# A change to a kernel

A Trainium2 kernel in raw Bass. Each change is traced through the code before it is run; then its result is given, and at the end why.

## The inputs

From the reference program:

~~~python
kernel_name = 'mk_seq_preln_d1_jaxref_r8_e61fa3'
~~~

The reference program's inputs, by name, type and shape:

~~~text
L0_attn_chunk: float32 [16, 512, 128]
L0_attn_Wq: float32 [128, 128]
L0_attn_bq: float32 [128]
L0_attn_Wk: float32 [128, 128]
L0_attn_bk: float32 [128]
L0_attn_Wv: float32 [128, 128]
L0_attn_bv: float32 [128]
L0_attn_Wo: float32 [128, 128]
L0_attn_bo: float32 [128]
L0_ffn_gate_w: float32 [8, 128]
L0_ffn_gate_b: float32 [8]
L0_ffn_w1: float32 [8, 256, 128]
L0_ffn_b1: float32 [8, 256]
L0_ffn_w3: float32 [8, 256, 128]
L0_ffn_b3: float32 [8, 256]
L0_ffn_w2: float32 [8, 128, 128]
L0_ffn_b2: float32 [8, 128]
L0_ffn_sw1: float32 [256, 128]
L0_ffn_sb1: float32 [256]
L0_ffn_sw3: float32 [256, 128]
L0_ffn_sb3: float32 [256]
L0_ffn_sw2: float32 [128, 128]
L0_ffn_sb2: float32 [128]
~~~

## The kernel

This version passes the check below.

~~~python
from contextlib import ExitStack
import concourse.bass as bass
from concourse import mybir
F32 = mybir.dt.float32
F32R = mybir.dt.float32r
ACT = mybir.ActivationFunctionType
ALU = mybir.AluOpType
AX_X = mybir.AxisListType.X
P = 128
D = 128
TOK = 512
CH = TOK // P
NR = 8
NE = NR + 1
LIMIT = 7.0
LN_EPS = 1e-5
DEN_EPS = 1e-6
ROUTE_STEPS = 19
LN_STEPS = 4
E_EXP = 6
BIG = 1e30
C_BUP, C_BQ, C_BK, C_BV, C_SB2, N_COL = 0, 4 * NE, 4 * NE + 1, 4 * NE + 2, 4 * NE + 3, 4 * NE + 4
def block_kernel(nc, x_in, w_up, w_down, attn_w, cols, rows, gate_w, b2rows, out):
    NB = x_in.shape[0] // TOK
    x_b = x_in.rearrange("(b c p) d -> b p c d", c=CH, p=P)
    out_b = out.rearrange("(b c p) d -> b p c d", c=CH, p=P)
    cw_dram = nc.dram_tensor("cw_dram", [2, NR, TOK], F32, kind="Internal").ap()
    with ExitStack() as ctx:
        def sb(name, shape, dt=F32):
            return ctx.enter_context(nc.sbuf_tensor(name, shape, dt))
        def bank(name):
            return ctx.enter_context(nc.psum_tensor(name, [P, TOK], F32))
        def sem(name):
            return ctx.enter_context(nc.semaphore(name))
        up_f32 = sb("up_f32", [P, NE, 4, P])
        down_f32 = sb("down_f32", [P, NE, D])
        up_hi, up_lo = sb("up_hi", [P, NE, 4, P], F32R), sb("up_lo", [P, NE, 4, P], F32R)
        down_hi, down_lo = sb("down_hi", [P, NE, D], F32R), sb("down_lo", [P, NE, D], F32R)
        attn_sb = sb("attn_sb", [P, 4, P])
        wov = sb("wov", [P, D])
        bvo = sb("bvo", [P, D])
        bv_wide = sb("bv_wide", [P, P])
        col = sb("col", [P, N_COL])
        row = sb("row", [P, D + NR])
        gate_f32 = sb("gate_f32", [P, NR])
        gate_split = sb("gate_split", [P, 2, NR], F32R)
        b2_sb = sb("b2_sb", [NR, D])
        ident = sb("ident", [P, P])
        causal = sb("causal", [P, P])
        rank = sb("rank", [P, NR])
        minus_half = sb("minus_half", [P, CH])
        x_sb = [sb(f"x_sb{i}", [P, CH, D]) for i in range(2)]
        stats1, mv1 = sb("stats1", [P, CH, 6]), sb("mv1", [P, 6, CH])
        stats2, mv2 = sb("stats2", [P, CH, 6]), sb("mv2", [P, 6, CH])
        var1, rstd1, shift1 = sb("var1", [P, CH]), sb("rstd1", [P, CH]), sb("shift1", [P, CH])
        var2, rstd2, shift2 = sb("var2", [P, CH]), sb("rstd2", [P, CH]), sb("shift2", [P, CH])
        xn = sb("xn", [P, CH, D])
        xnT = sb("xnT", [P, TOK])
        q_exp, q_relu, qf = sb("q_exp", [P, TOK]), sb("q_relu", [P, TOK]), sb("qf", [P, TOK])
        k_exp, k_relu, kf = sb("k_exp", [P, TOK]), sb("k_relu", [P, TOK]), sb("kf", [P, TOK])
        v1 = sb("v1", [P, CH, D + 1])
        a_diag = sb("a_diag", [P, CH, P])
        a_off = sb("a_off", [P, 6, P])
        x_bo = sb("x_bo", [P, CH, D])
        den, rden = sb("den", [P, CH]), sb("rden", [P, CH])
        y_sb = [sb(f"y_sb{i}", [P, CH, D]) for i in range(4)]
        yn = sb("yn", [P, CH, D])
        ynT_hi = [sb(f"ynT_hi{i}", [P, TOK], F32R) for i in range(2)]
        ynT_lo = [sb(f"ynT_lo{i}", [P, TOK], F32R) for i in range(2)]
        r_log = sb("r_log", [P, CH, NR])
        r_max, r_lg, r_ex = sb("r_max", [P, CH]), sb("r_lg", [P, CH, NR]), sb("r_ex", [P, CH, NR])
        r_sum, r_inv, r_sc = sb("r_sum", [P, CH]), sb("r_inv", [P, CH]), sb("r_sc", [P, CH, NR])
        r_b, r_m = sb("r_b", [P, CH, NR]), sb("r_m", [P, 2, CH])
        r_eq, r_w = sb("r_eq", [P, 2, CH, NR]), sb("r_w", [P, 2, CH, NR])
        r_f, r_oh = sb("r_f", [P, 2, CH]), sb("r_oh", [P, 2, CH, NR])
        r_b2, r_sel, r_cw = sb("r_b2", [P, CH, NR]), sb("r_sel", [P, CH, NR]), sb("r_cw", [P, CH, NR])
        cwT = [sb(f"cwT{i}", [NR, TOK]) for i in range(2)]
        cw_wide = sb("cw_wide", [P, NR, TOK])
        h3_sb = [[sb(f"h3_sb{i}{h}", [P, TOK]) for h in "gl"] for i in range(2)]
        gate_act = [sb(f"gate_act{i}", [P, TOK]) for i in range(2)]
        lin = [sb(f"lin{i}", [P, TOK]) for i in range(2)]
        glu = [sb(f"glu{i}", [P, TOK]) for i in range(2)]
        glu_w = [sb(f"glu_w{i}", [P, TOK]) for i in range(2)]
        act = [sb(f"act{i}", [P, TOK]) for i in range(2)]
        act_hi = [sb(f"act_hi{i}", [P, TOK], F32R) for i in range(2)]
        act_lo = [sb(f"act_lo{i}", [P, TOK], F32R) for i in range(2)]
        ffT = sb("ffT", [P, TOK])
        o_sb = [sb(f"o_sb{i}", [P, CH, D]) for i in range(2)]
        h_bank = [bank(f"h_bank{k}") for k in range(4)]
        ff_bank = bank("ff_bank")
        misc_bank = bank("misc_bank")
        at_bank = [bank(f"at_bank{k}") for k in range(2)]
        w_loaded = [sem(f"w_loaded{e}") for e in range(NE)]
        c_loaded, aw_loaded = sem("c_loaded"), sem("aw_loaded")
        x_loaded = [sem("x_loaded0"), sem("x_loaded1")]
        o_stored = [sem("o_stored0"), sem("o_stored1")]
        pool_const, dve_const = sem("pool_const"), sem("dve_const")
        w_hi_done, w_lo_done = sem("w_hi_done"), sem("w_lo_done")
        wov_mm, wov_ready = sem("wov_mm"), sem("wov_ready")
        ln1_step, ln2_step, route_step, den_step = (sem("ln1_step"), sem("ln2_step"),
                                                    sem("route_step"), sem("den_step"))
        rstd1_done, rstd2_done = sem("rstd1_done"), sem("rstd2_done")
        xn_ready, t1_done, xnT_ready = sem("xn_ready"), sem("t1_done"), sem("xnT_ready")
        q_mm, k_mm, v_mm = sem("q_mm"), sem("k_mm"), sem("v_mm")
        q_read, k_read = sem("q_read"), sem("k_read")
        qk_ready, v_ready = sem("qk_ready"), sem("v_ready")
        diag_mm, off_mm, off2_mm = sem("diag_mm"), sem("off_mm"), sem("off2_mm")
        diag_ready, off_ready, off2_ready = sem("diag_ready"), sem("off_ready"), sem("off2_ready")
        xbo_ready, num_mm, y_ready = sem("xbo_ready"), sem("num_mm"), sem("y_ready")
        yn_ready, t2_done = sem("yn_ready"), sem("t2_done")
        ynT_hi_ready, ynT_lo_ready = sem("ynT_hi_ready"), sem("ynT_lo_ready")
        gate_mm, lg_ready, ex_ready = sem("gate_mm"), sem("lg_ready"), sem("ex_ready")
        cw_ready, cwT_mm, cwT_ready = sem("cw_ready"), sem("cwT_mm"), sem("cwT_ready")
        h_ready, h3_copied, h_used = sem("h_ready"), sem("h3_copied"), sem("h_used")
        ga_ready, lin_ready, glu_ready = sem("ga_ready"), sem("lin_ready"), sem("glu_ready")
        cw_written, gluw_ready = sem("cw_written"), sem("gluw_ready")
        cw_loaded = [sem(f"cw_loaded{e}") for e in range(NR)]
        act_ready, act_hi_ready, act_lo_ready = sem("act_ready"), sem("act_hi_ready"), sem("act_lo_ready")
        down_done, ff_copied = sem("down_done"), sem("ff_copied")
        ffo_mm, o_ready = sem("ffo_mm"), sem("o_ready")
        OFF = [(0, 1), (0, 2), (0, 3), (2, 3), (1, 2), (1, 3)]
        def walk(eng, body):
            body(-2, 2, -1, False, False, False, True)
            body(-1, 3, -1, False, False, True, True)
            body(0, 0, 0, True, False, True, True)
            with eng.Fori(0, (NB - 4) // 4) as i:
                for j in range(1, 5):
                    body(4 * i + j, j % 4, 2 * i + j // 2, True, True, True, True)
            body(NB - 3, 1, (NB - 3) // 2, True, True, True, True)
            body(NB - 2, 2, (NB - 2) // 2, True, True, True, False)
            body(NB - 1, 3, (NB - 1) // 2, True, True, False, False)
            body(NB, 0, NB // 2, False, True, False, False)
        ROUTE_AT = {(6, 2): 0, (6, 3): 1, (7, 1): 2, (7, 2): 3, (7, 4): 4, (8, 1): 5,
                    (8, 2): 6, (8, 3): 7, (8, 4): 8}
        block = ctx.enter_context(nc.Block())
        @block.sync
        def _(sp):
            sp.dma_start(x_sb[0][:], x_b[0]).then_inc(x_loaded[0], 16)
            sp.dma_start(col[:], cols).then_inc(c_loaded, 16)
            sp.dma_start(attn_sb[:], attn_w).then_inc(aw_loaded, 16)
            sp.dma_start(row[:], rows).then_inc(c_loaded, 16)
            sp.dma_start(gate_f32[:], gate_w).then_inc(c_loaded, 16)
            sp.dma_start(b2_sb[:], b2rows).then_inc(c_loaded, 16)
            sp.dma_start(x_sb[1][:], x_b[1]).then_inc(x_loaded[1], 16)
            for e in range(NE):
                sp.dma_start(up_f32[:, e], w_up[:, e]).then_inc(w_loaded[e], 16)
                sp.dma_start(down_f32[:, e], w_down[:, e]).then_inc(w_loaded[e], 16)
            def body(n, q, h, ff, old, late, early):
                par = q % 2
                if ff:
                    sp.wait_ge(cwT_ready, n + 1)
                    sp.dma_start(cw_dram[par], cwT[par][:]).then_inc(cw_written, 16)
                    sp.wait_ge(cw_written, 16 * n + 16)
                    for e in range(NR):
                        if not (isinstance(n, int) and n == 0):
                            sp.wait_ge(gluw_ready, NR * n - NR + e + 1)
                        sp.dma_start(cw_wide[:, e], cw_dram[par, e:e + 1].broadcast_to([P, TOK])).then_inc(cw_loaded[e], 16)
                if early and not (isinstance(n, int) and (n < -1 or n + 3 >= NB)):
                    sp.wait_ge(xbo_ready, n + 2)
                    sp.wait_ge(xn_ready, n + 2)
                    sp.dma_start(x_sb[1 - par][:], x_b[n + 3]).then_inc(x_loaded[1 - par], 16)
                if old:
                    sp.wait_ge(o_ready, n)
                    sp.dma_start(out_b[n - 1], o_sb[1 - par][:]).then_inc(o_stored[1 - par], 16)
            walk(sp, body)
            for i in range(2):
                sp.wait_ge(o_stored[i], 16 * (NB // 2))
        @block.scalar
        def _(act_e):
            def split_hi(e):
                act_e.wait_ge(w_loaded[e], 32)
                act_e.activation(up_hi[:, e], up_f32[:, e], ACT.Copy).then_inc(w_hi_done, 1)
                act_e.activation(down_hi[:, e], down_f32[:, e], ACT.Copy).then_inc(w_hi_done, 1)
            def normalize(dst, src, rstd, shift, ready):
                for c in range(CH):
                    i = act_e.activation(dst[:, c], src[:, c], ACT.Identity, bias=shift[:, c:c + 1],
                                         scale=rstd[:, c:c + 1])
                i.then_inc(ready, 1)
            act_e.wait_ge(wov_mm, 1)
            act_e.activation(wov[:], at_bank[1][:, 0:D], ACT.Copy).then_inc(wov_ready, 1)
            act_e.activation(bvo[:], at_bank[1][:, D:2 * D], ACT.Copy).then_inc(wov_ready, 1)
            def body(n, q, h, ff, old, late, early):
                par = q % 2
                m = n + 1
                for e in range(NE):
                    u, r = 9 * n + e, (par + e) % 2
                    if ff:
                        act_e.wait_ge(h_ready, 4 * u + 1)
                        act_e.activation(h3_sb[r][0][:], h_bank[0][:], ACT.Identity,
                                         bias=col[:, 4 * e:4 * e + 1]).then_inc(h3_copied, 1)
                    if early and e == 8:
                        act_e.wait_ge(off_mm, m + 2)
                        if late:
                            act_e.wait_ge(num_mm, 2 * m + 2)
                        act_e.activation(a_off[:, 0:4], at_bank[1][:].rearrange("p (k t) -> p k t", t=P),
                                         ACT.Copy).then_inc(off_ready, 1)
                    if late and e == 0:
                        act_e.wait_ge(off2_mm, m + 1)
                        act_e.activation(a_off[:, 4:6], at_bank[0][:, 0:2 * P].rearrange("p (k t) -> p k t", t=P),
                                         ACT.Copy).then_inc(off2_ready, 1)
                    if late and e == 4:
                        act_e.wait_ge(t2_done, m + 1)
                        act_e.activation(ynT_hi[1 - par][:], at_bank[1][:], ACT.Copy).then_inc(ynT_hi_ready, 1)
                    if late and e == 3:
                        act_e.wait_ge(rstd2_done, 2 * m + 2)
                        if not (isinstance(m, int) and m < 1):
                            act_e.wait_ge(t2_done, m)
                        normalize(yn, y_sb[(q + 1) % 4], rstd2, shift2, yn_ready)
                    if early and e == 3:
                        act_e.wait_ge(t1_done, m + 2)
                        if late:
                            act_e.wait_ge(v_mm, m + 1)
                        act_e.activation(xnT[:], at_bank[0][:], ACT.Copy).then_inc(xnT_ready, 1)
                    if ff:
                        act_e.wait_ge(h_ready, 4 * u + 3)
                        act_e.activation(h3_sb[r][1][:], h_bank[2][:], ACT.Identity,
                                         bias=col[:, 4 * e + 2:4 * e + 3]).then_inc(h3_copied, 1)
                    if late and e == 6:
                        act_e.wait_ge(lg_ready, m + 1)
                        act_e.activation(r_ex[:], r_lg[:], ACT.Exp).then_inc(ex_ready, 1)
                    if early and e == 6:
                        act_e.activation(q_exp[:], at_bank[1][:], ACT.Exp,
                                         bias=col[:, C_BQ:C_BQ + 1]).then_inc(q_read, 1)
                        act_e.activation(k_exp[:], at_bank[0][:], ACT.Exp,
                                         bias=col[:, C_BK:C_BK + 1]).then_inc(k_read, 1)
                    if ff and e == 0:
                        act_e.wait_ge(cwT_mm, n + 1)
                        act_e.activation(cwT[par][:], misc_bank[0:NR, :], ACT.Copy).then_inc(cwT_ready, 1)
                    if ff and e > 0 and e != E_EXP or old and e == 0:
                        act_e.wait_ge(act_ready, u)
                        if not (isinstance(u, int) and u < 3):
                            act_e.wait_ge(down_done, u - 2)
                        act_e.activation(act_hi[1 - r][:], act[1 - r][:], ACT.Copy).then_inc(act_hi_ready, 1)
                    if ff:
                        act_e.wait_ge(ga_ready, u + 1)
                        act_e.activation(glu[r][:], gate_act[r][:],
                                         ACT.Gelu_apprx_sigmoid).then_inc(glu_ready, 1)
                    if old and e == 1:
                        act_e.wait_ge(down_done, NE * n)
                        act_e.activation(ffT[:], ff_bank[:], ACT.Identity,
                                         bias=col[:, C_SB2:C_SB2 + 1]).then_inc(ff_copied, 1)
                    if early and e == 0:
                        act_e.wait_ge(rstd1_done, 2 * m + 4)
                        if late:
                            act_e.wait_ge(t1_done, m + 1)
                        normalize(xn, x_sb[par], rstd1, shift1, xn_ready)
                    if early and e == 5:
                        act_e.wait_ge(k_mm, m + 2)
                        if late:
                            act_e.wait_ge(qk_ready, 2 * m + 2)
                        act_e.activation(q_relu[:], at_bank[1][:], ACT.Relu,
                                         bias=col[:, C_BQ:C_BQ + 1]).then_inc(q_read, 1)
                        act_e.activation(k_relu[:], at_bank[0][:], ACT.Relu,
                                         bias=col[:, C_BK:C_BK + 1]).then_inc(k_read, 1)
                    if isinstance(n, int) and n == -1:
                        split_hi(e)
            walk(act_e, body)
        @block.vector
        def _(dve):
            def chunk_bc(small):
                return small.unsqueeze(2).to_broadcast([P, CH, NR])
            def norm_stats(src, stats, mv, var, step, m, used):
                for c in range(CH):
                    i = dve.bn_stats(stats[:, c], src[:, c])
                i.then_inc(step, 1)
                if not (isinstance(m, int) and m < 1):
                    dve.wait_ge(used, 2 * m)
                dve.wait_ge(step, LN_STEPS * m + 1)
                dve.tensor_tensor(mv[:, 0], stats[:, :, 1], stats[:, :, 4], ALU.add)
                dve.tensor_tensor(mv[:, 1], stats[:, :, 1], stats[:, :, 4], ALU.subtract)
                dve.tensor_tensor(mv[:, 2], stats[:, :, 2], stats[:, :, 5], ALU.add).then_inc(step, 1)
                dve.wait_ge(step, LN_STEPS * m + 2)
                dve.tensor_scalar(mv[:, 3], mv[:, 0], -0.5, None, ALU.mult)
                dve.tensor_scalar(mv[:, 5], mv[:, 2], 1.0 / D, LN_EPS, ALU.mult, ALU.add)
                dve.scalar_tensor_tensor(mv[:, 4], mv[:, 1], 0.25, mv[:, 1], ALU.mult, ALU.mult).then_inc(step, 1)
                dve.wait_ge(step, LN_STEPS * m + 3)
                dve.tensor_tensor(var[:], mv[:, 4], mv[:, 5], ALU.add).then_inc(step, 1)
            def routing_scores(m):
                dve.wait_ge(gate_mm, m + 1)
                lg = misc_bank[:, 0:2 * CH * NR].rearrange("p (c k r) -> p c k r", k=2, r=NR)
                dve.tensor_copy(r_lg[:], lg[:, :, 1]).then_inc(route_step, 1)
                dve.wait_ge(route_step, ROUTE_STEPS * m + 1)
                dve.tensor_tensor(r_log[:], lg[:, :, 0], r_lg[:], ALU.add).then_inc(route_step, 1)
                dve.wait_ge(route_step, ROUTE_STEPS * m + 2)
                dve.reduce_max(r_max[:], r_log[:], AX_X).then_inc(route_step, 1)
                dve.wait_ge(route_step, ROUTE_STEPS * m + 3)
                dve.tensor_tensor(r_lg[:], r_log[:], chunk_bc(r_max[:]), ALU.subtract).then_inc(lg_ready, 1)
            def routing_choice(m, piece):
                def after(i):
                    dve.wait_ge(route_step, ROUTE_STEPS * m + i + 2)
                k = 0 if piece < 5 else 1
                src = (r_b, r_b2)[k]
                if piece == 0:
                    dve.wait_ge(ex_ready, m + 1)
                    dve.reduce_sum(r_sum[:], r_ex[:], AX_X).then_inc(route_step, 1)
                    after(2)
                    dve.reciprocal(r_inv[:], r_sum[:]).then_inc(route_step, 1)
                if piece == 1:
                    after(3)
                    dve.tensor_tensor(r_sc[:], r_ex[:], chunk_bc(r_inv[:]), ALU.mult).then_inc(route_step, 1)
                    after(4)
                    dve.tensor_tensor(r_b[:], r_sc[:], row[:, D:D + NR].unsqueeze(1).to_broadcast([P, CH, NR]),
                                      ALU.add).then_inc(route_step, 1)
                if piece in (2, 5):
                    after(5 + 6 * k)
                    dve.reduce_max(r_m[:, k], src[:], AX_X).then_inc(route_step, 1)
                    after(6 + 6 * k)
                    dve.tensor_tensor(r_eq[:, k], src[:], chunk_bc(r_m[:, k]), ALU.is_equal).then_inc(route_step, 1)
                if piece in (3, 6):
                    after(7 + 6 * k)
                    dve.tensor_tensor(r_w[:, k], r_eq[:, k], rank[:].unsqueeze(1).to_broadcast([P, CH, NR]),
                                      ALU.mult).then_inc(route_step, 1)
                    after(8 + 6 * k)
                    dve.reduce_max(r_f[:, k], r_w[:, k], AX_X).then_inc(route_step, 1)
                if piece in (4, 7):
                    after(9 + 6 * k)
                    dve.tensor_tensor(r_oh[:, k], r_w[:, k], chunk_bc(r_f[:, k]), ALU.is_equal).then_inc(route_step, 1)
                    after(10 + 6 * k)
                if piece == 4:
                    dve.scalar_tensor_tensor(r_b2[:], r_oh[:, 0], -BIG, r_b[:], ALU.mult, ALU.add).then_inc(route_step, 1)
                if piece == 7:
                    dve.tensor_tensor(r_sel[:], r_oh[:, 0], r_oh[:, 1], ALU.add).then_inc(route_step, 1)
                if piece == 8:
                    after(ROUTE_STEPS - 2)
                    dve.tensor_tensor(r_cw[:], r_sel[:], r_sc[:], ALU.mult).then_inc(cw_ready, 1)
            def body(n, q, h, ff, old, late, early):
                par = q % 2
                m = n + 1
                ahead = not (isinstance(n, int) and n + 3 >= NB)
                y = y_sb[(q + 1) % 4]
                for e in range(NE):
                    u, r = 9 * n + e, (par + e) % 2
                    def routing(place):
                        if late and (e, place) in ROUTE_AT:
                            routing_choice(m, ROUTE_AT[e, place])
                    if early and e == 8:
                        dve.wait_ge(diag_mm, m + 2)
                        if late:
                            dve.wait_ge(num_mm, 2 * m + 2)
                        dve.tensor_tensor(a_diag[:], at_bank[0][:].rearrange("p (c t) -> p c t", t=P),
                                          causal[:].unsqueeze(1).to_broadcast([P, CH, P]), ALU.mult).then_inc(diag_ready, 1)
                    if old and e == 3:
                        dve.wait_ge(ffo_mm, n)
                        if not (isinstance(n, int) and n < 3):
                            dve.wait_ge(o_stored[1 - par], 16 * (h - (1 if par == 0 else 0)))
                        dve.tensor_tensor(o_sb[1 - par][:], misc_bank[:].rearrange("p (c d) -> p c d", d=D),
                                          y_sb[(q + 3) % 4][:], ALU.add).then_inc(o_ready, 1)
                    if late and e == 1:
                        o = [at_bank[1 - g][:, 0:2 * (D + 1)].rearrange("p (c d) -> p c d", d=D + 1) for g in range(2)]
                        for g in range(2):
                            dve.wait_ge(num_mm, 2 * m + g + 1)
                            i = dve.tensor_scalar(den[:, 2 * g:2 * g + 2], o[g][:, :, D], DEN_EPS, None, ALU.add)
                        i.then_inc(den_step, 1)
                        dve.wait_ge(den_step, 2 * m + 1)
                        dve.reciprocal(rden[:], den[:]).then_inc(den_step, 1)
                        dve.wait_ge(den_step, 2 * m + 2)
                        dve.wait_ge(xbo_ready, m + 1)
                        for c in range(CH):
                            i = dve.scalar_tensor_tensor(y[:, c], o[c // 2][:, c % 2, 0:D], rden[:, c:c + 1], x_bo[:, c],
                                                         ALU.mult, ALU.add)
                        i.then_inc(y_ready, 1)
                    if late and e == 5:
                        routing_scores(m)
                    if ahead and e == 5:
                        dve.wait_ge(x_loaded[1 - par], 16 * (h + 2 + par))
                        norm_stats(x_sb[1 - par], stats1, mv1, var1, ln1_step, m + 2, rstd1_done)
                    if early and e == 6:
                        dve.wait_ge(v_mm, m + 2)
                        if late:
                            dve.wait_ge(num_mm, 2 * m + 2)
                        dve.tensor_tensor(v1[:, :, 0:D], misc_bank[:].rearrange("p (c d) -> p c d", d=D),
                                          bvo[:].unsqueeze(1).to_broadcast([P, CH, D]), ALU.add).then_inc(v_ready, 1)
                    if ff:
                        dve.wait_ge(h3_copied, 2 * u + 1)
                        dve.wait_ge(h_ready, 4 * u + 2)
                        dve.scalar_tensor_tensor(gate_act[r][:], h_bank[1][:], col[:, 4 * e + 1:4 * e + 2],
                                                 h3_sb[r][0][:], ALU.add, ALU.mult).then_inc(h_used, 1)
                    routing(0)
                    if late and e == 4:
                        dve.wait_ge(t2_done, m + 1)
                        dve.wait_ge(ynT_hi_ready, m + 1)
                        dve.tensor_tensor(ynT_lo[1 - par][:], at_bank[1][:], ynT_hi[1 - par][:].bitcast(F32),
                                          ALU.subtract).then_inc(ynT_lo_ready, 1)
                    if ff and e > 0 or old and e == 0:
                        dve.wait_ge(lin_ready, u)
                        if e == 1:
                            dve.wait_ge(glu_ready, u)
                            if not (isinstance(u, int) and u < 3):
                                dve.wait_ge(act_lo_ready, u - 2)
                            src = glu
                        else:
                            dve.wait_ge(gluw_ready, NR * n + (e - 1 if e else 0))
                            src = glu_w
                        dve.scalar_tensor_tensor(act[1 - r][:], lin[1 - r][:], 1.0, src[1 - r][:],
                                                 ALU.add, ALU.mult).then_inc(act_ready, 1)
                    if ff and e == E_EXP:
                        dve.wait_ge(act_ready, u)
                        dve.wait_ge(act_hi_ready, u - 1)
                        if not (isinstance(u, int) and u < 3):
                            dve.wait_ge(down_done, u - 2)
                        dve.tensor_copy(act_hi[1 - r][:], act[1 - r][:]).then_inc(act_hi_ready, 1)
                    routing(1)
                    if ff:
                        dve.wait_ge(h_used, 2 * u + 1)
                        dve.tensor_scalar(gate_act[r][:], gate_act[r][:], LIMIT, None, ALU.min).then_inc(ga_ready, 1)
                    routing(2)
                    if ff:
                        dve.wait_ge(h3_copied, 2 * u + 2)
                        dve.wait_ge(h_ready, 4 * u + 4)
                        dve.scalar_tensor_tensor(lin[r][:], h_bank[3][:], col[:, 4 * e + 3:4 * e + 4],
                                                 h3_sb[r][1][:], ALU.add, ALU.mult).then_inc(h_used, 1)
                    if early and e == 6:
                        dve.wait_ge(q_read, 2 * m + 4)
                        if late:
                            dve.wait_ge(off2_mm, m + 1)
                        dve.scalar_tensor_tensor(qf[:], q_exp[:], 1.0, q_relu[:], ALU.min, ALU.add).then_inc(qk_ready, 1)
                        dve.wait_ge(k_read, 2 * m + 4)
                        dve.scalar_tensor_tensor(kf[:], k_exp[:], 1.0, k_relu[:], ALU.min, ALU.add).then_inc(qk_ready, 1)
                    routing(3)
                    if late and e == 1:
                        dve.wait_ge(y_ready, m + 1)
                        norm_stats(y, stats2, mv2, var2, ln2_step, m, rstd2_done)
                    if ff:
                        dve.wait_ge(h_used, 2 * u + 2)
                        dve.tensor_scalar(lin[r][:], lin[r][:], LIMIT, -LIMIT, ALU.min, ALU.max).then_inc(lin_ready, 1)
                    routing(4)
            dve.wait_ge(x_loaded[0], 16)
            norm_stats(x_sb[0], stats1, mv1, var1, ln1_step, 0, rstd1_done)
            dve.wait_ge(c_loaded, 64)
            dve.tensor_copy(bv_wide[:], col[:, C_BV:C_BV + 1].to_broadcast([P, P])).then_inc(dve_const, 1)
            dve.tensor_copy(gate_split[:, 0], gate_f32[:]).then_inc(dve_const, 1)
            dve.wait_ge(dve_const, 2)
            dve.tensor_tensor(gate_split[:, 1], gate_f32[:], gate_split[:, 0].bitcast(F32), ALU.subtract).then_inc(dve_const, 1)
            dve.wait_ge(pool_const, 7)
            walk(dve, body)
        @block.gpsimd
        def _(pool):
            def ones_where_zero(t, base, pattern, chan, count):
                pool.wait_ge(pool_const, count)
                pool.affine_select(out=t, in_=t, compare_op=ALU.not_equal, fill=1.0, base=base,
                                   pattern=pattern, channel_multiplier=chan).then_inc(pool_const, 1)
            pool.memset(minus_half[:], -0.5).then_inc(pool_const, 1)
            pool.memset(ident[:], 0.0).then_inc(pool_const, 1)
            pool.memset(causal[:], 1.0).then_inc(pool_const, 1)
            pool.memset(v1[:], 1.0).then_inc(pool_const, 1)
            ones_where_zero(ident[:], 0, [[-1, P]], 1, 2)
            pool.iota(rank[:], pattern=[[-1, NR]], base=NR, channel_multiplier=0,
                      allow_small_or_imprecise_dtypes=True).then_inc(pool_const, 1)
            pool.wait_ge(pool_const, 3)
            pool.affine_select(out=causal[:], in_=causal[:], compare_op=ALU.is_ge, fill=0.0, base=0,
                               pattern=[[1, P]], channel_multiplier=-1).then_inc(pool_const, 1)
            def rsqrt(var, mv, rstd, shift, step, m, done, used):
                pool.wait_ge(step, LN_STEPS * (m + 1))
                if not (isinstance(m, int) and m < 1):
                    pool.wait_ge(used, m)
                pool.tensor_tensor(rstd[:], var[:], minus_half[:], ALU.pow).then_inc(done, 1)
                pool.wait_ge(done, 2 * m + 1)
                pool.tensor_tensor(shift[:], mv[:, 3], rstd[:], ALU.mult).then_inc(done, 1)
            def body(n, q, h, ff, old, late, early):
                par = q % 2
                ahead = not (isinstance(n, int) and n + 3 >= NB)
                m = n + 1
                for e in range(NE):
                    u, r = 9 * n + e, (par + e) % 2
                    if ff and e >= 1 and e not in (1, 2, 3, 4, 5, 6, 7, 8):
                        pool.wait_ge(glu_ready, u + 1)
                        pool.wait_ge(cw_loaded[e - 1], 16 * n + 16)
                        pool.tensor_tensor(glu_w[r][:], glu[r][:], cw_wide[:, e - 1], ALU.mult).then_inc(gluw_ready, 1)
                    if late and e == 2:
                        rsqrt(var2, mv2, rstd2, shift2, ln2_step, m, rstd2_done, yn_ready)
                    if isinstance(n, int) and n == -2 and e == 0:
                        rsqrt(var1, mv1, rstd1, shift1, ln1_step, 0, rstd1_done, xn_ready)
                    if ahead and e == 6:
                        rsqrt(var1, mv1, rstd1, shift1, ln1_step, m + 2, rstd1_done, xn_ready)
                    if ff and e > 0 or old and e == 0:
                        pool.wait_ge(act_hi_ready, u)
                        pool.tensor_tensor(act_lo[1 - r][:], act[1 - r][:], act_hi[1 - r][:].bitcast(F32),
                                           ALU.subtract).then_inc(act_lo_ready, 1)
                    if ff and e >= 1 and e in (1, 2, 3, 4, 5, 6, 7, 8):
                        pool.wait_ge(glu_ready, u + 1)
                        pool.wait_ge(cw_loaded[e - 1], 16 * n + 16)
                        pool.tensor_tensor(glu_w[r][:], glu[r][:], cw_wide[:, e - 1], ALU.mult).then_inc(gluw_ready, 1)
                    if early and e == 8:
                        if isinstance(n, int) and n == -2:
                            pool.wait_ge(c_loaded, 64)
                        if late:
                            pool.wait_ge(y_ready, m + 1)
                        pool.tensor_tensor(x_bo[:], x_sb[par][:], row[:, 0:D].unsqueeze(1).to_broadcast([P, CH, D]),
                                           ALU.add).then_inc(xbo_ready, 1)
                    if isinstance(n, int) and n == -1:
                        pool.wait_ge(w_hi_done, 2 * e + 2)
                        pool.tensor_tensor(up_lo[:, e], up_f32[:, e], up_hi[:, e].bitcast(F32), ALU.subtract).then_inc(w_lo_done, 1)
                        pool.tensor_tensor(down_lo[:, e], down_f32[:, e], down_hi[:, e].bitcast(F32), ALU.subtract).then_inc(w_lo_done, 1)
            walk(pool, body)
        @block.tensor
        def _(pe):
            def three(out_ap, w_hi, w_lo, x_hi, x_lo, start=True, stop=True):
                pe.matmul(out_ap, w_hi, x_hi, start=start, stop=False)
                pe.matmul(out_ap, w_hi, x_lo, start=False, stop=False)
                return pe.matmul(out_ap, w_lo, x_hi, start=False, stop=stop)
            def transposes(dst, src):
                for c in range(CH):
                    i = pe.transpose(dst[:, c * P:(c + 1) * P], src(c), ident[:])
                return i
            pe.wait_ge(aw_loaded, 16)
            pe.wait_ge(dve_const, 1)
            pe.matmul(at_bank[1][:, 0:D], attn_sb[:, 2], attn_sb[:, 3], start=True, stop=True)
            pe.matmul(at_bank[1][:, D:2 * D], bv_wide[:], attn_sb[:, 3], start=True, stop=True).then_inc(wov_mm, 1)
            def scores(dst, s, t):
                return pe.matmul(dst, kf[:, s * P:(s + 1) * P], qf[:, t * P:(t + 1) * P], start=True, stop=True)
            pe.wait_ge(pool_const, 5)
            def up(n, par, e):
                u = 9 * n + e
                if e == 0:
                    pe.wait_ge(ynT_hi_ready, n + 1)
                    pe.wait_ge(ynT_lo_ready, n + 1)
                if isinstance(n, int) and n == 0:
                    pe.wait_ge(w_lo_done, 2 * e + 2)
                for k in range(4):
                    if not (isinstance(u, int) and u == 0):
                        pe.wait_ge(h_used if k % 2 else h3_copied, 2 * u - 1 + k // 2)
                    three(h_bank[k][:], up_hi[:, e, k], up_lo[:, e, k], ynT_hi[par][:],
                          ynT_lo[par][:]).then_inc(h_ready, 1)
            def down(n, par, e):
                pe.wait_ge(act_lo_ready, 9 * n + e + 1)
                if e == 0:
                    if not (isinstance(n, int) and n == 0):
                        pe.wait_ge(ff_copied, n)
                    pe.wait_ge(cwT_ready, n + 1)
                    pe.matmul(ff_bank[:], b2_sb[:], cwT[par][:], start=True, stop=False)
                r = (par + e) % 2
                three(ff_bank[:], down_hi[:, e], down_lo[:, e], act_hi[r][:], act_lo[r][:],
                      start=False, stop=(e == NE - 1)).then_inc(down_done, 1)
            def batch_rows(n):
                pe.wait_ge(ff_copied, n)
                transposes(misc_bank, lambda c: ffT[:, c * P:(c + 1) * P]).then_inc(ffo_mm, 1)
            def logits(n, par):
                pe.wait_ge(ynT_lo_ready, n + 2)
                if isinstance(n, int) and n == -1:
                    pe.wait_ge(dve_const, 3)
                elif not (isinstance(n, int) and n == 0):
                    pe.wait_ge(o_ready, n)
                for c in range(CH):
                    t = slice(c * P, (c + 1) * P)
                    dst = misc_bank[:, 2 * NR * c:2 * NR * (c + 1)]
                    pe.matmul(dst, ynT_hi[1 - par][:, t], gate_split[:].rearrange("p k r -> p (k r)"), start=True, stop=False)
                    i = pe.matmul(dst[:, 0:NR], ynT_lo[1 - par][:, t], gate_split[:, 0], start=False, stop=True)
                i.then_inc(gate_mm, 1)
            def body(n, q, h, ff, old, late, early):
                par = q % 2
                m = n + 1
                for e in range(NE):
                    if ff and not (isinstance(n, int) and n == 0 and e == 0):
                        up(n, par, e)
                    if isinstance(n, int) and n == -1 and e == 5:
                        up(0, 0, 0)
                    if ff and e == 0:
                        pe.wait_ge(cw_ready, n + 1)
                        if not (isinstance(n, int) and n + 1 >= NB):
                            pe.wait_ge(v_ready, n + 2)
                        for c in range(CH):
                            i = pe.transpose(misc_bank[0:NR, c * P:(c + 1) * P], r_cw[:, c], ident[:])
                        i.then_inc(cwT_mm, 1)
                    if ff and e >= 2:
                        down(n, par, e - 2)
                    if old and e < 2:
                        down(n - 1, 1 - par, NE - 2 + e)
                    if late and e == 0:
                        pe.wait_ge(v_ready, m + 1)
                        pe.wait_ge(off_ready, m + 1)
                        pe.wait_ge(off2_ready, m + 1)
                        for c in range(CH):
                            dst = at_bank[1 - c // 2][:, (c % 2) * (D + 1):(c % 2 + 1) * (D + 1)]
                            for s in range(c + 1):
                                w = a_diag[:, c] if s == c else a_off[:, OFF.index((s, c))]
                                i = pe.matmul(dst, w, v1[:, s], start=(s == 0), stop=(s == c))
                            if c % 2:
                                i.then_inc(num_mm, 1)
                    if old and e == 2:
                        batch_rows(n)
                    if early and e == 2:
                        if late:
                            pe.wait_ge(y_ready, m + 1)
                        pe.wait_ge(xn_ready, m + 2)
                        transposes(at_bank[0], lambda c: xn[:, c]).then_inc(t1_done, 1)
                    if late and e == 3:
                        pe.wait_ge(yn_ready, m + 1)
                        transposes(at_bank[1], lambda c: yn[:, c]).then_inc(t2_done, 1)
                    if late and e == 4:
                        logits(n, par)
                    if early and e == 4:
                        pe.wait_ge(xnT_ready, m + 2)
                        if late:
                            pe.wait_ge(ynT_lo_ready, m + 1)
                        if isinstance(n, int) and n == -2:
                            pe.wait_ge(wov_ready, 2)
                        pe.matmul(at_bank[1][:], attn_sb[:, 0], xnT[:], start=True, stop=True).then_inc(q_mm, 1)
                        pe.matmul(at_bank[0][:], attn_sb[:, 1], xnT[:], start=True, stop=True).then_inc(k_mm, 1)
                    if early and e == 5:
                        if late:
                            pe.wait_ge(lg_ready, m + 1)
                        for c in range(CH):
                            i = pe.matmul(misc_bank[:, c * D:(c + 1) * D], xnT[:, c * P:(c + 1) * P], wov[:],
                                          start=True, stop=True)
                        i.then_inc(v_mm, 1)
                    if early and e == 7:
                        pe.wait_ge(qk_ready, 2 * m + 4)
                        for c in range(CH):
                            i = scores(at_bank[0][:, c * P:(c + 1) * P], c, c)
                        i.then_inc(diag_mm, 1)
                        pe.wait_ge(k_read, 2 * m + 4)
                        for k in range(4):
                            i = scores(at_bank[1][:, k * P:(k + 1) * P], *OFF[k])
                        i.then_inc(off_mm, 1)
                    if early and e == 8:
                        pe.wait_ge(diag_ready, m + 2)
                        for k in range(2):
                            i = scores(at_bank[0][:, k * P:(k + 1) * P], *OFF[4 + k])
                        i.then_inc(off2_mm, 1)
            walk(pe, body)
def kernel(**inputs):
    import numpy as _np
    import concourse.bacc as _bacc
    from concourse import mybir as _mybir
    from concourse.bass_utils import run_bass_kernel_spmd as _run
    a = {k: _np.asarray(v) for k, v in inputs.items()}
    ffn, attn = "L0_ffn_", "L0_attn_"
    x = a[attn + "chunk"]
    def up(name):
        w = _np.concatenate([a[ffn + "s" + name][None], a[ffn + name]])
        return w.reshape(w.shape[0], -1, 2, w.shape[2]).transpose(3, 0, 2, 1)
    def up_bias(name):
        b = _np.concatenate([a[ffn + "s" + name][None], a[ffn + name]])
        return b.reshape(b.shape[0], -1, 2).transpose(1, 0, 2)
    w_up = _np.stack([up("w3"), up("w1")], axis=3).reshape(128, 9, 4, 128)
    b_up = _np.stack([up_bias("b3"), up_bias("b1")], axis=3).reshape(128, 36)
    w_down = _np.concatenate([a[ffn + "sw2"][None], a[ffn + "w2"]]).transpose(2, 0, 1)
    attn_w = _np.stack([a[attn + "Wq"].T, a[attn + "Wk"].T, a[attn + "Wv"], a[attn + "Wo"].T], axis=1)
    cols = _np.concatenate([b_up] + [a[k][:, None] for k in (attn + "bq", attn + "bk", attn + "bv", ffn + "sb2")], axis=1)
    rows = _np.broadcast_to(_np.concatenate([a[attn + "bo"], a[ffn + "gate_b"]])[None], (128, 136))
    arrays = {
        "in_x": x.reshape(-1, x.shape[-1]), "in_w_up": w_up, "in_w_down": w_down, "in_attn_w": attn_w,
        "in_cols": cols, "in_rows": rows, "in_gate_w": a[ffn + "gate_w"].T,
        "in_b2rows": a[ffn + "b2"],
    }
    arrays = {k: _np.ascontiguousarray(v) for k, v in arrays.items()}
    nc = _bacc.Bacc("TRN2", target_bir_lowering=False, num_devices=1)
    args = [nc.dram_tensor(k, v.shape, _mybir.dt.from_np(v.dtype), kind="ExternalInput").ap()
            for k, v in arrays.items()]
    args.append(nc.dram_tensor("out", arrays["in_x"].shape, _mybir.dt.float32, kind="ExternalOutput").ap())
    block_kernel(nc, *args)
    r = _run(nc, [arrays], core_ids=[0])
    return r.results[0]["out"].reshape(x.shape)
~~~

## The check

Each version is built for the chip and then run in the instruction-level simulator with its race detector on. The run must end, and the outputs must be finite and agree with the reference within bounds. A version can fail by a data race, a semaphore race, a deadlock, NaN or inf, wrong values, a read of memory that it has not written, or a refusal by the build. The simulator fills memory that was never written with NaN and refuses most reads of bytes that still belong to an earlier tile.

## Change 1, to the kernel above

~~~diff
--- before.py
+++ after.py
@@ -15,10 +15,9 @@
 LIMIT = 7.0
 LN_EPS = 1e-5
 DEN_EPS = 1e-6
-ROUTE_STEPS = 19
+ROUTE_STEPS = 7
 LN_STEPS = 4
 E_EXP = 6
-BIG = 1e30
 C_BUP, C_BQ, C_BK, C_BV, C_SB2, N_COL = 0, 4 * NE, 4 * NE + 1, 4 * NE + 2, 4 * NE + 3, 4 * NE + 4
 def block_kernel(nc, x_in, w_up, w_down, attn_w, cols, rows, gate_w, b2rows, out):
     NB = x_in.shape[0] // TOK
@@ -47,7 +46,7 @@
         b2_sb = sb("b2_sb", [NR, D])
         ident = sb("ident", [P, P])
         causal = sb("causal", [P, P])
-        rank = sb("rank", [P, NR])
+        earlier = sb("earlier", [P, NR, NR])
         minus_half = sb("minus_half", [P, CH])
         x_sb = [sb(f"x_sb{i}", [P, CH, D]) for i in range(2)]
         stats1, mv1 = sb("stats1", [P, CH, 6]), sb("mv1", [P, 6, CH])
@@ -70,10 +69,11 @@
         r_log = sb("r_log", [P, CH, NR])
         r_max, r_lg, r_ex = sb("r_max", [P, CH]), sb("r_lg", [P, CH, NR]), sb("r_ex", [P, CH, NR])
         r_sum, r_inv, r_sc = sb("r_sum", [P, CH]), sb("r_inv", [P, CH]), sb("r_sc", [P, CH, NR])
-        r_b, r_m = sb("r_b", [P, CH, NR]), sb("r_m", [P, 2, CH])
-        r_eq, r_w = sb("r_eq", [P, 2, CH, NR]), sb("r_w", [P, 2, CH, NR])
-        r_f, r_oh = sb("r_f", [P, 2, CH]), sb("r_oh", [P, 2, CH, NR])
-        r_b2, r_sel, r_cw = sb("r_b2", [P, CH, NR]), sb("r_sel", [P, CH, NR]), sb("r_cw", [P, CH, NR])
+        r_b = sb("r_b", [P, CH, NR])
+        r_gt, r_eq = sb("r_gt", [P, CH, NR, NR]), sb("r_eq", [P, CH, NR, NR])
+        r_tie, r_before = sb("r_tie", [P, CH, NR, NR]), sb("r_before", [P, CH, NR, NR])
+        r_place = sb("r_place", [P, CH, NR])
+        r_cw = sb("r_cw", [P, CH, NR])
         cwT = [sb(f"cwT{i}", [NR, TOK]) for i in range(2)]
         cw_wide = sb("cw_wide", [P, NR, TOK])
         h3_sb = [[sb(f"h3_sb{i}{h}", [P, TOK]) for h in "gl"] for i in range(2)]
@@ -110,6 +110,8 @@
         yn_ready, t2_done = sem("yn_ready"), sem("t2_done")
         ynT_hi_ready, ynT_lo_ready = sem("ynT_hi_ready"), sem("ynT_lo_ready")
         gate_mm, lg_ready, ex_ready = sem("gate_mm"), sem("lg_ready"), sem("ex_ready")
+        biased_ready, compared = sem("biased_ready"), sem("compared")
+        order_step, before_ready = sem("order_step"), sem("before_ready")
         cw_ready, cwT_mm, cwT_ready = sem("cw_ready"), sem("cwT_mm"), sem("cwT_ready")
         h_ready, h3_copied, h_used = sem("h_ready"), sem("h3_copied"), sem("h_used")
         ga_ready, lin_ready, glu_ready = sem("ga_ready"), sem("lin_ready"), sem("glu_ready")
@@ -130,8 +132,7 @@
             body(NB - 2, 2, (NB - 2) // 2, True, True, True, False)
             body(NB - 1, 3, (NB - 1) // 2, True, True, False, False)
             body(NB, 0, NB // 2, False, True, False, False)
-        ROUTE_AT = {(6, 2): 0, (6, 3): 1, (7, 1): 2, (7, 2): 3, (7, 4): 4, (8, 1): 5,
-                    (8, 2): 6, (8, 3): 7, (8, 4): 8}
+        ROUTE_AT = {(6, 2): 0, (6, 3): 1, (6, 4): 4, (8, 1): 2, (8, 2): 3}
         block = ctx.enter_context(nc.Block())
         @block.sync
         def _(sp):
@@ -287,42 +288,30 @@
                 dve.tensor_tensor(r_lg[:], r_log[:], chunk_bc(r_max[:]), ALU.subtract).then_inc(lg_ready, 1)
             def routing_choice(m, piece):
                 def after(i):
-                    dve.wait_ge(route_step, ROUTE_STEPS * m + i + 2)
-                k = 0 if piece < 5 else 1
-                src = (r_b, r_b2)[k]
+                    dve.wait_ge(route_step, ROUTE_STEPS * m + i)
                 if piece == 0:
                     dve.wait_ge(ex_ready, m + 1)
                     dve.reduce_sum(r_sum[:], r_ex[:], AX_X).then_inc(route_step, 1)
-                    after(2)
+                    after(4)
                     dve.reciprocal(r_inv[:], r_sum[:]).then_inc(route_step, 1)
                 if piece == 1:
-                    after(3)
+                    after(5)
                     dve.tensor_tensor(r_sc[:], r_ex[:], chunk_bc(r_inv[:]), ALU.mult).then_inc(route_step, 1)
-                    after(4)
+                    after(6)
                     dve.tensor_tensor(r_b[:], r_sc[:], row[:, D:D + NR].unsqueeze(1).to_broadcast([P, CH, NR]),
-                                      ALU.add).then_inc(route_step, 1)
-                if piece in (2, 5):
-                    after(5 + 6 * k)
-                    dve.reduce_max(r_m[:, k], src[:], AX_X).then_inc(route_step, 1)
-                    after(6 + 6 * k)
-                    dve.tensor_tensor(r_eq[:, k], src[:], chunk_bc(r_m[:, k]), ALU.is_equal).then_inc(route_step, 1)
-                if piece in (3, 6):
-                    after(7 + 6 * k)
-                    dve.tensor_tensor(r_w[:, k], r_eq[:, k], rank[:].unsqueeze(1).to_broadcast([P, CH, NR]),
-                                      ALU.mult).then_inc(route_step, 1)
-                    after(8 + 6 * k)
-                    dve.reduce_max(r_f[:, k], r_w[:, k], AX_X).then_inc(route_step, 1)
-                if piece in (4, 7):
-                    after(9 + 6 * k)
-                    dve.tensor_tensor(r_oh[:, k], r_w[:, k], chunk_bc(r_f[:, k]), ALU.is_equal).then_inc(route_step, 1)
-                    after(10 + 6 * k)
+                                      ALU.add).then_inc(biased_ready, 1)
                 if piece == 4:
-                    dve.scalar_tensor_tensor(r_b2[:], r_oh[:, 0], -BIG, r_b[:], ALU.mult, ALU.add).then_inc(route_step, 1)
-                if piece == 7:
-                    dve.tensor_tensor(r_sel[:], r_oh[:, 0], r_oh[:, 1], ALU.add).then_inc(route_step, 1)
-                if piece == 8:
-                    after(ROUTE_STEPS - 2)
-                    dve.tensor_tensor(r_cw[:], r_sel[:], r_sc[:], ALU.mult).then_inc(cw_ready, 1)
+                    mine = r_b[:].unsqueeze(3).to_broadcast([P, CH, NR, NR])
+                    other = r_b[:].unsqueeze(2).to_broadcast([P, CH, NR, NR])
+                    dve.wait_ge(biased_ready, m + 1)
+                    dve.tensor_tensor(r_gt[:], other, mine, ALU.is_gt)
+                    dve.tensor_tensor(r_eq[:], other, mine, ALU.is_equal).then_inc(compared, 1)
+                if piece == 2:
+                    dve.wait_ge(before_ready, m + 1)
+                    dve.reduce_sum(r_place[:], r_before[:], AX_X).then_inc(route_step, 1)
+                if piece == 3:
+                    after(7)
+                    dve.scalar_tensor_tensor(r_cw[:], r_place[:], 2.0, r_sc[:], ALU.is_lt, ALU.mult).then_inc(cw_ready, 1)
             def body(n, q, h, ff, old, late, early):
                 par = q % 2
                 m = n + 1
@@ -431,7 +420,7 @@
             dve.tensor_copy(gate_split[:, 0], gate_f32[:]).then_inc(dve_const, 1)
             dve.wait_ge(dve_const, 2)
             dve.tensor_tensor(gate_split[:, 1], gate_f32[:], gate_split[:, 0].bitcast(F32), ALU.subtract).then_inc(dve_const, 1)
-            dve.wait_ge(pool_const, 7)
+            dve.wait_ge(pool_const, 8)
             walk(dve, body)
         @block.gpsimd
         def _(pool):
@@ -444,11 +433,13 @@
             pool.memset(causal[:], 1.0).then_inc(pool_const, 1)
             pool.memset(v1[:], 1.0).then_inc(pool_const, 1)
             ones_where_zero(ident[:], 0, [[-1, P]], 1, 2)
-            pool.iota(rank[:], pattern=[[-1, NR]], base=NR, channel_multiplier=0,
-                      allow_small_or_imprecise_dtypes=True).then_inc(pool_const, 1)
+            pool.memset(earlier[:], 1.0).then_inc(pool_const, 1)
             pool.wait_ge(pool_const, 3)
             pool.affine_select(out=causal[:], in_=causal[:], compare_op=ALU.is_ge, fill=0.0, base=0,
                                pattern=[[1, P]], channel_multiplier=-1).then_inc(pool_const, 1)
+            pool.wait_ge(pool_const, 6)
+            pool.affine_select(out=earlier[:], in_=earlier[:], compare_op=ALU.is_ge, fill=0.0, base=-1,
+                               pattern=[[1, NR], [-1, NR]], channel_multiplier=0).then_inc(pool_const, 1)
             def rsqrt(var, mv, rstd, shift, step, m, done, used):
                 pool.wait_ge(step, LN_STEPS * (m + 1))
                 if not (isinstance(m, int) and m < 1):
@@ -487,6 +478,13 @@
                             pool.wait_ge(y_ready, m + 1)
                         pool.tensor_tensor(x_bo[:], x_sb[par][:], row[:, 0:D].unsqueeze(1).to_broadcast([P, CH, D]),
                                            ALU.add).then_inc(xbo_ready, 1)
+                    if late and e == 6:
+                        pool.wait_ge(compared, m + 1)
+                        for c in range(CH):
+                            i = pool.tensor_tensor(r_tie[:, c], r_eq[:, c], earlier[:], ALU.mult)
+                        i.then_inc(order_step, 1)
+                        pool.wait_ge(order_step, m + 1)
+                        pool.tensor_tensor(r_before[:], r_gt[:], r_tie[:], ALU.add).then_inc(before_ready, 1)
                     if isinstance(n, int) and n == -1:
                         pool.wait_ge(w_hi_done, 2 * e + 2)
                         pool.tensor_tensor(up_lo[:, e], up_f32[:, e], up_hi[:, e].bitcast(F32), ALU.subtract).then_inc(w_lo_done, 1)
~~~

### Trace

1. The hunks, in order.
 - `ROUTE_STEPS` 19 to 7; `BIG` removed.
 - `rank` gives way to `earlier` [P, 8, 8].
 - `r_m, r_w, r_f, r_oh, r_b2, r_sel` go; `r_gt, r_eq, r_tie, r_before` [P, 4, 8, 8] and `r_place` [P, 4, 8] arrive.
 - New semaphores `biased_ready, compared, order_step, before_ready`.
 - `ROUTE_AT` now has five entries: (6,2):0, (6,3):1, (6,4):4, (8,1):2, (8,2):3.
 - `routing_choice` is rewritten on Vector; its wait on `pool_const` goes 7 to 8.
 - GpSimd builds `earlier` in place of the `rank` iota.
 - GpSimd gains a block at `late and e == 6`.

2. Is 7 the number of `route_step` increments per m? `routing_scores` makes three: copy, add, `reduce_max`. Then come `r_sum`, `r_inv`, `r_sc` (pieces 0 and 1) and `r_place` (piece 2). The `r_b` add increments `biased_ready` and the last op `cw_ready`. That is 3+4 = 7. For m=0 the waits are 1, 2, 3, then `after(4)`, `after(5)`, `after(6)`, `after(7)`. Each equals the increment of its producer. For m=1 the waits are 8 to 14, starting from 7. In the loop m = 4i+j+1 is symbolic and the algebra is the same. All increments come from Vector in program order, so no wait can be met by a different one. Closed.

3. Are the pieces run in dependence order? (6,2) makes `r_sum, r_inv`; (6,3) `r_sc, r_b`; (6,4) compares; (8,1) reduces `r_before`; (8,2) makes `r_cw`. Every name is written before its read, under that name. The Trainium skill warns that Vector's pipeline flush does not make a same-engine read-after-write safe. `r_b` to the compares has `dve.wait_ge(biased_ready, m + 1)`, `r_place` to `r_cw` has `after(7)`, and `r_sc` was already covered by `after(6)`. Closed.

4. Only the second compare increments `compared`. Could GpSimd read `r_gt` before it has landed? `r_gt` is the instruction just ahead of `r_eq` on Vector, whose queue the skill gives as strict FIFO with each op's pipe emptied before the next. The increment of the later op therefore covers the earlier write. GpSimd reads `r_gt` after `pool.wait_ge(compared, m + 1)`. Closed.

5. GpSimd to GpSimd: four `r_tie[:, c]` products, the last incrementing `order_step`, then `pool.wait_ge(order_step, m + 1)` and the add. The skill warns that consecutive Pool instructions are not a barrier between cores. Each core, however, takes its own 16 partitions in order, and an instruction completes only when all eight cores have. The last product's increment therefore follows all four. `order_step` rises by one per late body, starting at m=0: values 1, 2, 3. Closed by that wait.

6. `earlier`: the `pool_const` sequence is minus_half 1, ident 2, causal 3, v1 4, ident select 5, earlier memset 6, causal select 7, earlier select 8. The select on `earlier` waits for 6, its memset. The tensor engine's 5 still covers `ident`. GpSimd itself reads `earlier` with no direct wait for 8. Vector waits `dve.wait_ge(pool_const, 8)` before `walk`, and GpSimd's read follows `compared`, which Vector increments later. Ordered.

7. Values. `affine_select` forms -1 + j - k over pattern `[[1, NR], [-1, NR]]` and keeps 1.0 where that is >= 0, so `earlier[j,k]` = 1 exactly when k < j. The direction agrees with `causal`, which keeps t - p >= 0. `mine` varies with j and `other` with k, so `r_gt[c,j,k]` is b_k > b_j. The sum over innermost k counts the experts ahead of j. Entries with place 0 or 1 pass `is_lt` 2.0, giving 1.0 times `r_sc`. For a tie of experts 2 and 5, expert 5 counts expert 2 and not the reverse, so the lower index wins. The old `rank` ran from 8 down to 1 and its maximum picked the lowest index too. `r_tie` and `r_gt` never both hold 1. Same selection, two per token.

8. Operand legality. The skill calls the tensor_tensor layout three 3-D patterns, with partitions apart from the steps. `other` has steps (8, 0, 1) with counts (4, 8, 8): three free dims. `mine` has (8, 1, 0). `r_gt` is contiguous, and `r_tie[:, c]` has two free dims. GpSimd touches only SBUF, and every tensor starts at partition 0, so no quadrant mismatch arises. All is fp32. Net growth is about 3.5 KiB on a total near 188 KiB against about 208, so space closes.

9. Reuse across m. Can Vector's `r_gt`/`r_eq` for m+1 overtake GpSimd's reads for m? Piece 2 of m waits `before_ready` m+1, incremented by the add that reads `r_gt`; the products reading `r_eq` finished before `order_step`. Piece 4 of m+1 comes later on Vector. Can GpSimd overwrite `r_before` or `r_tie` early? It first waits `compared` m+2, which Vector issues after the reduce for m, itself confirmed by `after(7)`. `r_cw`: the tensor engine's transposes for n=m precede its `logits` in the same body, and Vector waits `gate_mm` for those before the next `r_cw`. Closed.

10. Deadlock at GpSimd e=6. It does `rsqrt`, `act_lo`, `glu_w`, then waits `compared`. Vector reaches (6,4) after `lin_ready` of e=6. In that stretch Vector needs `gluw_ready` 8n+5 (GpSimd e=5), `h_ready` 4u+4, `h3_copied`, `q_read`, `k_read`, `v_mm`. The tensor engine's `up` for e=6 needs `h_used` from e=5, and its earlier `down(n, 3)` needs `act_lo` from GpSimd e=4. Scalar's e=6 needs `lg_ready`, from Vector e=5, and `ga_ready`, from Vector earlier in e=6. Nothing needs GpSimd past its e=6 `glu_w`, which precedes the new wait. Vector at e=7 needs `gluw_ready` 8n+6, again that `glu_w`.

11. Vector at e=8 needs 8n+7 from GpSimd e=7, reachable because `compared` has been issued, and then `before_ready`, also issued at e=6. No cycle.

12. First trip n=-1, m=0: `ff` is false, so GpSimd at e=6 does `rsqrt`, waits `compared` 1, then `w_hi_done` 14. Vector needs `gate_mm` 1, from `logits` at e=4. The tensor engine's `up(0, 0, 0)` at e=5 needs `w_lo_done` 2, from GpSimd e=0. Scalar's splits do not wait on GpSimd's e=6 block. The last late body is n=NB-2, m=NB-1, where both sides run; body NB-1 has `late` false on both. Counts match.

13. Removed blocks: the waits at (7,1) to (8,4) served only deleted routing buffers. Neighbouring gate and linear ops carry their own `h_used`, `ga_ready` and `lin_ready` waits. No stale name of the removed buffers remains in the changed regions.

14. Forecast: no fault found. The riskiest access is GpSimd's read of `r_gt` and `r_eq` and their later reuse, closed by `pool.wait_ge(compared, m + 1)` and `dve.wait_ge(before_ready, m + 1)`. The remaining doubt is a builder rule on the broadcast 3-D operands or the comparison ops.

Verdict before the run: it passes the check (chance of passing: 88 in 100).

### Result

The version passed the check.

## Why change 1 passed

A near version was refused by the build:

~~~text
AssertionError: tensor_tensor on nc.gpsimd: is_gt with in0 dt.float32, in1 dt.float32 and out dt.float32 has no Pool-engine datapath: with a floating-point out the Pool engine runs only pow, or add, subtract and mult on floating-point inputs (neuron-cc: NCC_IBIR766 "the Pool engine only supports pow/add/subtract/mult for float TensorTensor", or NCC_IXCG966 / NCC_IXCG083 when in0 is a 32- or 64-bit integer); use nc.vector.tensor_tensor
  line 418, in block_kernel: @block.gpsimd
  line 490, in _: walk(pool, body)
  line 125, in walk: body(-1, 3, -1, False, False, True, True)
  line 478, in body: pool.tensor_tensor(r_gt[:], other, mine, ALU.is_gt)
~~~

From that version to this one (the hunks that bear on the fault; one other is left out):

~~~diff
--- before.py
+++ after.py
@@ -111,5 +111,6 @@
         ynT_hi_ready, ynT_lo_ready = sem("ynT_hi_ready"), sem("ynT_lo_ready")
         gate_mm, lg_ready, ex_ready = sem("gate_mm"), sem("lg_ready"), sem("ex_ready")
-        biased_ready, order_step, before_ready = sem("biased_ready"), sem("order_step"), sem("before_ready")
+        biased_ready, compared = sem("biased_ready"), sem("compared")
+        order_step, before_ready = sem("order_step"), sem("before_ready")
         cw_ready, cwT_mm, cwT_ready = sem("cw_ready"), sem("cwT_mm"), sem("cwT_ready")
         h_ready, h3_copied, h_used = sem("h_ready"), sem("h3_copied"), sem("h_used")
@@ -132,5 +133,5 @@
             body(NB - 1, 3, (NB - 1) // 2, True, True, False, False)
             body(NB, 0, NB // 2, False, True, False, False)
-        ROUTE_AT = {(6, 2): 0, (6, 3): 1, (8, 1): 2, (8, 2): 3}
+        ROUTE_AT = {(6, 2): 0, (6, 3): 1, (6, 4): 4, (8, 1): 2, (8, 2): 3}
         block = ctx.enter_context(nc.Block())
         @block.sync
@@ -300,4 +301,10 @@
                     dve.tensor_tensor(r_b[:], r_sc[:], row[:, D:D + NR].unsqueeze(1).to_broadcast([P, CH, NR]),
                                       ALU.add).then_inc(biased_ready, 1)
+                if piece == 4:
+                    mine = r_b[:].unsqueeze(3).to_broadcast([P, CH, NR, NR])
+                    other = r_b[:].unsqueeze(2).to_broadcast([P, CH, NR, NR])
+                    dve.wait_ge(biased_ready, m + 1)
+                    dve.tensor_tensor(r_gt[:], other, mine, ALU.is_gt)
+                    dve.tensor_tensor(r_eq[:], other, mine, ALU.is_equal).then_inc(compared, 1)
                 if piece == 2:
                     dve.wait_ge(before_ready, m + 1)
@@ -473,15 +480,10 @@
                                            ALU.add).then_inc(xbo_ready, 1)
                     if late and e == 6:
-                        mine = r_b[:].unsqueeze(3).to_broadcast([P, CH, NR, NR])
-                        other = r_b[:].unsqueeze(2).to_broadcast([P, CH, NR, NR])
-                        pool.wait_ge(biased_ready, m + 1)
-                        pool.tensor_tensor(r_gt[:], other, mine, ALU.is_gt)
-                        pool.tensor_tensor(r_ge[:], other, mine, ALU.is_ge).then_inc(order_step, 1)
-                        pool.wait_ge(order_step, 2 * m + 1)
+                        pool.wait_ge(compared, m + 1)
                         for c in range(CH):
-                            i = pool.tensor_tensor(r_tie[:, c], r_ge[:, c], earlier[:], ALU.mult)
+                            i = pool.tensor_tensor(r_tie[:, c], r_eq[:, c], earlier[:], ALU.mult)
                         i.then_inc(order_step, 1)
-                        pool.wait_ge(order_step, 2 * m + 2)
-                        pool.tensor_tensor(r_before[:], r_gt[:], r_tie[:], ALU.max).then_inc(before_ready, 1)
+                        pool.wait_ge(order_step, m + 1)
+                        pool.tensor_tensor(r_before[:], r_gt[:], r_tie[:], ALU.add).then_inc(before_ready, 1)
                     if isinstance(n, int) and n == -1:
                         pool.wait_ge(w_hi_done, 2 * e + 2)
~~~

The place most likely to break was the choice of engine for each new op. The rule comes from the near version's message, not from a skill page: with a floating-point out, the Pool engine "runs only pow, or add, subtract and mult on floating-point inputs".

That version issued `pool.tensor_tensor(r_gt[:], other, mine, ALU.is_gt)` and was refused at that line. By the same rule its `ALU.is_ge` and `ALU.max` calls would also be refused (not run, since the build stopped at the first).

The passing version moves the comparison into piece 4 on Vector, `dve.tensor_tensor(r_gt[:], other, mine, ALU.is_gt)` and its `ALU.is_equal` partner. For the routing, GpSimd keeps only `ALU.mult` and `ALU.add`, both on fp32. Because `r_eq` excludes the cases in `r_gt`, the two sets are disjoint and `ALU.add` gives what `max` was to give.

The new handoff is held by `pool.wait_ge(compared, m + 1)` and `dve.wait_ge(before_ready, m + 1)`. `(6, 4): 4` places the compares after `r_b` on Vector, and `dve.wait_ge(biased_ready, m + 1)` guards that read. With `route_step` rising 7 times per m, every wait matches its producer.

The trace in hindsight. Steps 2, 9 and 10 decided it: counts, reuse and absence of a cycle hold on recount. Step 8 never tested which ops GpSimd accepts. Step 14's doubt named the broadcast operands and the comparison ops, which run on Vector in this version; the result settles all of these.

Step 4, "each op's pipe emptied before the next": the Trainium skill adds that an op that is not held starts earlier, and that DRAIN is no visibility fence. Whether `r_eq`'s increment covers `r_gt` on a chip is inference; the pass does not settle it.

Step 13, "served only deleted routing buffers": `after(5)` in the old piece 2 guarded `r_b`, which is kept. Its replacement is `dve.wait_ge(biased_ready, m + 1)`.

To carry over. When elementwise work moves to GpSimd, check each `tensor_tensor` ALU op against what the Pool engine accepts for a floating-point out (pow, add, subtract, mult), then check the waits both ways across the new handoff.
